# A change to a kernel

A Trainium2 kernel in Tile. Each change is traced through the code before it is run; then its result is given, and at the end why.

## The inputs

From the reference program:

~~~python
kernel_name = 'mk_adaln_d1_jaxref_r4_b07c2d'
_drawn_inputs = setup_inputs
def setup_inputs(seed: int=0):
    np.random.seed(seed)
    _w = jnp.asarray
    def _L0_attn_setup():
        import jax, jax.numpy as jnp
        import numpy as np
        B, P, D = (8, 256, 256)
        H, N = (16, 64)
        key = jax.random.key(seed)
        k1, k2, k3 = jax.random.split(key, 3)
        inputs = jax.random.normal(k1, (B, P, D), dtype=jnp.float32)
        w_qkv = jax.random.normal(k2, (H, 3, D, N), dtype=jnp.float32) * 0.05
        w_o = jax.random.normal(k3, (N * H, D), dtype=jnp.float32) * 0.05
        return {'inputs': inputs, 'w_qkv': w_qkv, 'w_o': w_o}
    _L0_attn_in = _L0_attn_setup()
    def _L0_ffn_setup():
        import jax, jax.numpy as jnp
        import numpy as np
        B, S, HID, DFF, E, K = (4, 512, 256, 1024, 8, 512)
        key = jax.random.key(seed)
        ks = jax.random.split(key, 4)
        sc_h = 1.0 / np.sqrt(HID)
        sc_f = 1.0 / np.sqrt(DFF)
        return {'x': jax.random.normal(ks[0], (B, S, HID), jnp.float32), 'router_w': jax.random.normal(ks[1], (HID, E), jnp.float32) * sc_h, 'router_b': jnp.zeros((E,), jnp.float32), 'w1': jax.random.normal(ks[2], (E, HID, DFF), jnp.float32) * sc_h, 'b1': jnp.zeros((E, DFF), jnp.float32), 'w2': jax.random.normal(ks[3], (E, DFF, HID), jnp.float32) * sc_f, 'b2': jnp.zeros((E, HID), jnp.float32)}
    _L0_ffn_in = _L0_ffn_setup()
    _L0_c = _w((lambda *s: np.random.randn(*s).astype(np.float32) * 0.05)(8, 256))
    _L0_wmod = _w((lambda *s: np.random.randn(*s).astype(np.float32) * 0.05)(256, 6 * 256) * 256 ** (-0.5))
    _d = {'L0_attn_inputs': _L0_attn_in['inputs'], 'L0_attn_w_qkv': _L0_attn_in['w_qkv'], 'L0_attn_w_o': _L0_attn_in['w_o'], 'L0_ffn_router_w': _L0_ffn_in['router_w'], 'L0_ffn_router_b': _L0_ffn_in['router_b'], 'L0_ffn_w1': _L0_ffn_in['w1'], 'L0_ffn_b1': _L0_ffn_in['b1'], 'L0_ffn_w2': _L0_ffn_in['w2'], 'L0_ffn_b2': _L0_ffn_in['b2'], 'L0_c': _L0_c, 'L0_wmod': _L0_wmod}
    _x0 = _d['L0_attn_inputs']
    _d['L0_attn_inputs'] = jax.random.normal(jax.random.fold_in(jax.random.key(seed), 1), (8, 1024, 256), dtype=_x0.dtype)
    del _x0
    return _d
def setup_inputs(seed=0):
    import zlib
    import numpy as np
    out = dict(_drawn_inputs(seed))
    spreads = {'L0_ffn_router_b': (0.0, 2.0), 'L0_ffn_b1': (0.0, 2.0), 'L0_ffn_b2': (0.0, 2.0)}
    factors = {'L0_attn_w_qkv': 3.036, 'L0_attn_w_o': 3.014}
    for name, (base, spread) in spreads.items():
        noise = np.random.default_rng([zlib.crc32(name.encode()), seed]).standard_normal(out[name].shape)
        drawn = base * np.exp(spread * noise) if base else spread * noise
        out[name] = jnp.asarray(drawn.astype(out[name].dtype))
    for name, factor in factors.items():
        out[name] = (out[name] * factor).astype(out[name].dtype)
    return out
~~~

## The kernel

This version passes the check below. Parts that the changes do not touch are left out, as marked.

~~~python
from contextlib import ExitStack
import concourse.bass as bass
import concourse.tile as tile
from concourse import mybir
from concourse._compat import with_exitstack
from concourse.masks import make_identity, make_upper_triangular
F32 = mybir.dt.float32
BF16 = mybir.dt.bfloat16
I32 = mybir.dt.int32
AF = mybir.ActivationFunctionType
ALU = mybir.AluOpType
AX = mybir.AxisListType
PSUM = bass.MemoryType.PSUM
DRAM = bass.MemoryType.DRAM
P = 128
EPS = 1e-5
@with_exitstack
def adaln_block(
    ctx: ExitStack,
    tc: tile.TileContext,
    x: bass.AP,
    w_qkv: bass.AP,
    w_o: bass.AP,
    router_w: bass.AP,
    router_b: bass.AP,
    w1: bass.AP,
    b1: bass.AP,
    w2: bass.AP,
    b2: bass.AP,
    c: bass.AP,
    wmod: bass.AP,
    out: bass.AP,
):
    nc = tc.nc
    B, S, D = x.shape
    H, _, _, N = w_qkv.shape
    E, _, F = w1.shape
    K = 512
    KC = D // P
    NT = S // P
    NTT = B * NT
    NP = H // 2
    QB = 512
    FC = F // P
    KT = K // P
    ROW = D + E
    scale = 1.0 / N**0.5
    const = ctx.enter_context(tc.tile_pool(name="const", bufs=1))
    dram = ctx.enter_context(tc.tile_pool(name="dram", bufs=1, space=DRAM))
    ident = const.tile([P, P], F32, name="ident")
    make_identity(nc, ident)
    ones = const.tile([P, P], F32, name="ones")
    nc.gpsimd.memset(ones, 1.0)
    mhalf = const.tile([P, 1], F32, name="mhalf")
    nc.gpsimd.memset(mhalf, -0.5)
    rw = const.tile([P, KC, E], F32, name="rw")
    nc.sync.dma_start(rw, router_w.rearrange("(k p) e -> p k e", p=P))
    rb = const.tile([P, E], F32, name="rb")
    nc.sync.dma_start(rb, router_b.rearrange("(o e) -> o e", o=1).to_broadcast([P, E]))
    ident_b = const.tile([P, P], BF16, name="ident_b")
    nc.vector.tensor_copy(ident_b, ident)
    three = const.tile([P, P], BF16, name="three")
# ... lines 63 to 65 left out
    b1_sb = const.tile([P, E, FC], F32, name="b1_sb")
    nc.sync.dma_start(b1_sb, b1.rearrange("e (f p) -> p e f", p=P))
    scores = const.tile([P, KT, E, NTT // KT], F32, name="scores")
    modT = const.tile([P, 2 * KC, B], F32, name="modT")
    mod_d = dram.tile([B, 3 * D], F32, name="mod_d")
    gb_d = dram.tile([B, D], F32, name="gb_d")
    rows_d = dram.tile([B * S, ROW], F32, name="rows_d")
    with tc.tile_pool(name="setup", bufs=1) as sp, tc.tile_pool(
        name="setup_ps", bufs=2, space=PSUM
    ) as spp:
        wm = sp.tile([P, KC, 6 * D], F32, name="wm")
        nc.sync.dma_start(wm, wmod.rearrange("(k p) m -> p k m", p=P))
        c_sb = sp.tile([B, D], F32, name="c_sb")
        nc.scalar.dma_start(c_sb, c)
        sig = sp.tile([B, D], F32, name="sig")
# ... lines 81 to 83 left out
        silu = sp.tile([B, D], F32, name="silu")
        nc.vector.tensor_mul(silu, c_sb, sig)
        sT = sp.tile([P, KC, B], F32, name="sT")
        for k in range(KC):
            pt = spp.tile([P, B], F32, tag="small", name=f"pt{k}")
            nc.tensor.transpose(pt, silu[:, k * P : (k + 1) * P], ident[:B, :B])
            nc.vector.tensor_copy(sT[:, k, :], pt)
        for m in range(2 * KC):
            pm = spp.tile([P, B], F32, tag="small", name=f"pm{m}")
            for k in range(KC):
                nc.tensor.matmul(
                    pm, wm[:, k, m * P : (m + 1) * P], sT[:, k, :],
                    start=(k == 0), stop=(k == KC - 1),
                )
            nc.vector.tensor_scalar_add(modT[:, m, :], pm, 1.0 if m >= KC else 0.0)
        mrow = sp.tile([B, 4 * D], F32, name="mrow")
        for h in range(2):
            pr = spp.tile([B, 2 * D], F32, tag="row", name=f"pr{h}")
# ... lines 102 to 108 left out
        for i in (0, 3):
            g = mrow[:, i * D : (i + 1) * D]
            sign = sp.tile([B, D], F32, name=f"sign{i}")
            nc.vector.tensor_scalar(sign, g, 0.0, 2.0, op0=ALU.is_ge, op1=ALU.mult)
            size = sp.tile([B, D], F32, name=f"size{i}")
# ... lines 114 to 118 left out
    def rstd_of(pool, mv, n, name):
        ve = pool.tile([P, n], F32, tag="ve", name=f"ve_{name}")
        nc.gpsimd.tensor_scalar(ve, mv[:, :, 1], EPS, 1.0, op0=ALU.add, op1=ALU.mult)
        rs = pool.tile([P, n], F32, tag="rs", name=f"rs_{name}")
        nc.gpsimd.tensor_tensor(rs, ve, mhalf[:, :1].to_broadcast([P, n]), ALU.pow)
        return rs
    def stats_of(pool, src, n, name):
        mv = pool.tile([P, n, nc.vector.BN_AGGR_DIM], F32, tag="mv", name=f"mv_{name}")
        for i in range(n):
            st = pool.tile([P, nc.vector.BN_STATS_DIM], F32, tag="st", name=f"st_{name}_{i}")
            nc.vector.bn_stats(st, src[:, i, :])
            nc.vector.bn_aggr(mv[:, i, :], st)
        return mv
    NSU = B * NP * 2
    PB = 16
    QH = QB // 2
    LAG = 6
    attn = ExitStack()
    wp = attn.enter_context(tc.tile_pool(name="wts", bufs=1))
    work = attn.enter_context(tc.tile_pool(name="work", bufs=2))
    small = attn.enter_context(tc.tile_pool(name="small", bufs=4))
    ps_s = attn.enter_context(tc.tile_pool(name="ps_s", bufs=2, space=PSUM))
    ps_b = attn.enter_context(tc.tile_pool(name="ps_b", bufs=1, space=PSUM))
    ps_av = attn.enter_context(tc.tile_pool(name="ps_av", bufs=1, space=PSUM))
    ps_m = attn.enter_context(tc.tile_pool(name="ps_m", bufs=1, space=PSUM))
    wq = wp.tile([P, KC, 3, H, N], F32, name="wq")
    wo = wp.tile([P, NP, D], F32, name="wo")
    parts_of = [wp.tile([P, 4, 2, N], BF16, name=f"parts{i}") for i in range(2)]
# ... lines 147 to 156 left out
    tops, turned, rows_of, less, probs, sums, avs = {}, {}, {}, {}, {}, {}, {}
    oT_d = [dram.tile([NP, P, S], F32, name=f"oT_d{b}") for b in range(B)]
    steps = {}
    def at(g, where, f, *args):
        steps.setdefault((g, where), []).append((f, args))
    def run(g, where):
        for f, args in steps.pop((g, where), ()):
            f(*args)
    ln_x = {}
    def ln_load(b, t):
        ln_x[b, t] = small.tile([P, 2, D], F32, tag="lnx", name=f"lnx{b}_{t}", bufs=2)
        nc.sync.dma_start(
            ln_x[b, t], x[b, 2 * t * P : (2 * t + 2) * P, :].rearrange("(i p) d -> p i d", p=P)
        )
    def ln_stats(b, t):
        ln_x[b, t] = ln_x[b, t], stats_of(small, ln_x[b, t], 2, f"a{b}_{t}")
    def ln_norm(b, t):
        xt, mv = ln_x[b, t]
        rs = rstd_of(small, mv, 2, f"a{b}_{t}")
        for i in range(2):
            nc.gpsimd.tensor_scalar(
                xt[:, i, :], xt[:, i, :], mv[:, i, 0:1], rs[:, i : i + 1],
                op0=ALU.subtract, op1=ALU.mult,
            )
    def ln_out(b, t):
        if t == 0:
            hTs[b] = work.tile([P, KC, S], F32, tag="hT", name=f"hT{b}")
        xt = ln_x.pop((b, t))[0]
        pt = ps_m.tile([P, KC, 2 * P], F32, tag="mm", name=f"ptx{b}_{t}")
# ... lines 186 to 199 left out
    def ln_task(b, t, g):
        at(g - 4, "load", ln_load, b, t)
        at(g - 2, "post", ln_stats, b, t)
        at(g - 1, "pool", ln_norm, b, t)
        at(g, "m2", ln_out, b, t)
    def qk_task(b, p, i):
        a, half = (1, i) if i < 2 else (0, i - 2)
        if half == 0:
            qks[b, p, a] = work.tile([P, S], F32, tag="qk"[a], name=f"qk{a}_{b}_{p}")
        pq = ps_m.tile([P, 512], F32, tag="mm", name=f"pq{b}_{p}_{i}")
# ... lines 210 to 220 left out
    def v_task(b, g, t):
        if t == 0:
            vs[b, g] = work.tile([P, NT, 4 * N], F32, tag="v", name=f"v{b}_{g}")
        pv = ps_m.tile([P, 2, 4 * N], F32, tag="mm", name=f"pv{b}_{g}_{t}")
# ... lines 225 to 234 left out
    def unit(u):
        return u // (2 * NP), u // 2 % NP, u % 2
    def scores_mm(u, c):
        b, p, h = unit(u)
        qt, kt = qks[b, p, 0], qks[b, p, 1]
        ps = ps_s.tile([P, 2, QB], F32, tag="s", name=f"s{u}_{c}")
        for j in range(2):
            r = slice(j * N, (j + 1) * N)
            nc.tensor.matmul(
                ps[:, j, :], kt[r, c * P : (c + 1) * P], qt[r, h * QB : (h + 1) * QB],
                start=True, stop=True,
            )
        return ps
    def scores_out(u, c, ps):
        probs[u, c] = work.tile([P, 2, QB], F32, tag="p", name=f"p{u}_{c}", bufs=PB)
        nc.scalar.copy(probs[u, c], ps)
        if c == 0:
            return
        if c == 1:
            tops[u] = work.tile([P, 2, QB], F32, tag="top", name=f"top{u}", bufs=1)
        nc.vector.tensor_tensor(tops[u], probs[u, 0] if c == 1 else tops[u], ps, ALU.max)
    def max_turn(u):
        top = tops.pop(u)
        turned[u] = ps_s.tile([P, 8, P], F32, tag="s", name=f"tt{u}")
        for j in range(2):
            for t in range(4):
                nc.tensor.transpose(
                    turned[u][:, 4 * j + t, :], top[:, j, t * P : (t + 1) * P], ident
                )
    def split_max(u):
        nm = ps_m.tile([P, 2, 8], F32, tag="mm", name=f"nm{u}")
        nc.vector.tensor_reduce(nm[:, 0, :], turned.pop(u), AX.X, ALU.max, negate=True)
        part = [
            parts_of[u % 2][:, :, :, i].rearrange("p t j -> p j t") for i in range(3)
        ]
        whole, rest = (nm[:, i, :].rearrange("p (j t) -> p j t", j=2) for i in range(2))
        nc.vector.tensor_copy(part[0], whole)
        nc.vector.tensor_sub(rest, whole, part[0])
        nc.vector.tensor_copy(part[1], rest)
        nc.vector.tensor_sub(part[2], rest, part[1])
    def max_rows(u):
        pn = ps_m.tile([P, QB], BF16, tag="mm", name=f"pn{u}")
        for t in range(4):
            for j in range(2):
                nc.tensor.transpose(
                    pn[j * N : (j + 1) * N, t * P : (t + 1) * P],
                    parts_of[u % 2][:, t, j, :], ident_b,
                )
        rows_of[u] = work.tile([P, QB], BF16, tag="nr", name=f"nr{u}")
        nc.scalar.copy(rows_of[u], pn)
    def max_spread(u):
        less[u] = ps_b.tile([P, 2, QB], F32, tag="less", name=f"less{u}")
        rows = rows_of.pop(u)
        for j in range(2):
            r = slice(j * N, (j + 1) * N)
            nc.tensor.matmul(less[u][:, j, :], three[r, :], rows[r, :], start=True, stop=True)
    def subtract(u, c):
        nc.vector.tensor_tensor(probs[u, c], probs[u, c], less[u], ALU.add)
    def exp_of(u, c):
        nc.scalar.activation(probs[u, c], probs[u, c], AF.Exp)
    def values_mm(u, c):
        b, p, h = unit(u)
        if c == 0:
            avs[u] = ps_av.tile([P, QB], F32, tag="av", name=f"av{u}")
        v, pT = vs[b, p // 2], probs[u, c]
        for j in range(2):
            hh = 2 * (p % 2) + j
            nc.tensor.matmul(
                avs[u][j * N : (j + 1) * N, :], v[:, c, hh * N : (hh + 1) * N], pT[:, j, :],
                start=(c == 0), stop=(c == NT - 1),
            )
    def values_out(u):
        b, p, h = unit(u)
        if h == 0:
            oTs[b, p] = work.tile([P, S], F32, tag="oT", name=f"oT{b}_{p}", bufs=2)
        nc.scalar.copy(oTs[b, p][:, h * QB : (h + 1) * QB], avs.pop(u))
    def add_up(u, i):
        pts = [probs.pop((u, 2 * i + k)) for k in range(2)]
        if i == 0:
            sums[u] = work.tile([P, 2, QB], F32, tag="acc", name=f"acc{u}")
            nc.gpsimd.tensor_tensor(sums[u], pts[0], pts[1], ALU.add)
        else:
            for pt in pts:
                nc.gpsimd.tensor_tensor(sums[u], sums[u], pt, ALU.add)
    den_d, rden_d = {}, {}
    at_hand = {(B - 1, p): None for p in (NP - 2, NP - 1)}
    def den_out(u):
        pd = ps_m.tile([P, QH], F32, tag="mm", name=f"pd{u}")
        den_mm(pd, sums.pop(u))
        den_store(u, pd)
    def den_mm(pd, src, start=True, stop=True):
        for j in range(2):
            for i in range(2):
                r = (2 * j + i) * 32
                nc.tensor.matmul(
                    pd[r : r + 32, :], ones[:, :32], src[:, j, i * QH : (i + 1) * QH],
                    start=start, stop=stop, tile_position=(0, r),
                )
    def den_store(u, pd):
        b, p, h = unit(u)
        den = small.tile([P, QH], F32, tag="den", name=f"den{u}", bufs=2)
        nc.scalar.copy(den, pd)
        if h == 0:
            den_d[b, p] = dram.tile([2, S], F32, name=f"den_d{b}_{p}")
        nc.sync.dma_start(
            den_d[b, p][:, h * QB : (h + 1) * QB].rearrange("j (i q) -> j i q", i=2),
            den[::32, :],
        )
    dens = {}
    def den_load(b, p):
        dens[b, p] = small.tile([P, 2 * S // P], F32, tag="dq", name=f"dq{b}_{p}", bufs=2)
        nc.sync.dma_start(
            dens[b, p], den_d.pop((b, p)).rearrange("j s -> (j s)").rearrange("(p c) -> p c", p=P)
        )
    def den_inv(b, p):
        nc.vector.reciprocal(dens[b, p], dens[b, p])
        rd = dram.tile([2, S], F32, name=f"rden_d{b}_{p}")
        nc.sync.dma_start(
            rd.rearrange("j s -> (j s)").rearrange("(p c) -> p c", p=P), dens.pop((b, p))
        )
        rden_d[b, p] = rd
    def den_spread(b, p):
        dens[b, p] = work.tile([P, S], F32, tag="rb", name=f"rb{b}_{p}", bufs=1)
        rd = rden_d.pop((b, p))
        for j in range(2):
            nc.sync.dma_start(
                dens[b, p][j * N : (j + 1) * N, :], rd[j : j + 1, :].to_broadcast([N, S])
            )
    def den_mul(b, p):
        oT = oTs.pop((b, p))
        if (b, p) == (B - 1, NP - 1):
            nc.vector.tensor_mul(oT, oT, dens.pop((b, p)))
        else:
            nc.gpsimd.tensor_tensor(oT, oT, dens.pop((b, p)), ALU.mult)
        if (b, p) in at_hand:
            at_hand[b, p] = oT
        else:
            nc.sync.dma_start(oT_d[b][p], oT)
    o_x, o_h, o_t = {}, {}, {}
    def out_load(b, t):
        if t == 0:
            mods[b] = work.tile([P, 3, D], F32, tag="mod", name=f"mod{b}", bufs=1)
# ... lines 377 to 380 left out
        o_x[b, t] = small.tile([P, 1, D], F32, tag="ox", name=f"ox{b}_{t}", bufs=3)
        nc.sync.dma_start(o_x[b, t][:, 0, :], x[b, t * P : (t + 1) * P, :])
        o_t[b, t] = work.tile([P, NP, P], F32, tag="ot", name=f"ot{b}_{t}")
        nc.sync.dma_start(
            o_t[b, t], oT_d[b][:, :, t * P : (t + 1) * P].rearrange("n p s -> p n s")
        )
    def out_proj(pool, b, t):
        n = f"{b}_{t}"
        po = pool.tile([P, D], F32, tag="mm", name=f"po{n}")
        ot = o_t.pop((b, t))
        for p in range(NP):
            for m in range(2):
                nc.tensor.matmul(
                    po[m * N : (m + 1) * N, :], ot[:, p, m * N : (m + 1) * N], wo[:, p, :],
                    start=(p == 0), stop=(p == NP - 1),
                )
        out_add(b, t, po)
    def out_add(b, t, po):
        n = f"{b}_{t}"
        x1 = o_x[b, t]
        tmp = small.tile([P, D], F32, tag="at", name=f"at{n}", bufs=2)
        nc.vector.tensor_mul(tmp, po, mods[b][:, 0, :])
        nc.vector.tensor_add(x1[:, 0, :], x1[:, 0, :], tmp)
        nc.sync.dma_start(out[b, t * P : (t + 1) * P, :], x1[:, 0, :])
        o_h[b, t] = stats_of(small, x1, 1, f"b{n}")
    def out_norm(b, t):
        n = f"{b}_{t}"
        mv = o_h[b, t]
        rs = rstd_of(small, mv, 1, f"b{n}")
        x1 = o_x.pop((b, t))[:, 0, :]
        row = small.tile([P, ROW], F32, tag="row", name=f"row{n}", bufs=6)
        h2 = row[:, :D]
        nc.gpsimd.tensor_scalar(
            h2, x1, mv[:, 0, 0:1], rs, op0=ALU.subtract, op1=ALU.mult
        )
        nc.gpsimd.tensor_mul(h2, h2, mods[b][:, 2, :])
        nc.gpsimd.tensor_add(h2, h2, mods[b][:, 1, :])
        o_h[b, t] = row
    def out_turn(pool, b, t, tag="mm"):
        n = f"{b}_{t}"
        pt = pool.tile([P, 2, KC, P], F32, tag=tag, name=f"pth{n}")
        for i in range(2):
            h2 = o_h[b, t + i]
            for k in range(KC):
                for m in range(2):
                    c0 = k * P + m * N
                    nc.tensor.matmul(
                        pt[m * N : (m + 1) * N, i, k, :], h2[:, c0 : c0 + N], ident,
                        start=True, stop=True,
                    )
        h2T = small.tile([P, 2, KC, P], F32, tag="h2T", name=f"h2T{n}", bufs=1)
        nc.scalar.copy(h2T, pt)
        o_x[b, t] = h2T
    def out_route(pool, b, t, tag="mm"):
        n = f"{b}_{t}"
        h2T = o_x.pop((b, t))
        pl = pool.tile([P, 2, E], F32, tag=tag, name=f"pl{n}")
        for i in range(2):
            for k in range(KC):
                for m in range(2):
                    nc.tensor.matmul(
                        pl[m * N : (m + 1) * N, i, :], h2T[:, i, k, m * N : (m + 1) * N],
                        rw[:, k, :], start=(k == 0), stop=(k == KC - 1),
                    )
        lg = small.tile([P, 2, E], F32, tag="lg", name=f"lg{n}")
        nc.vector.tensor_add(lg, pl, rb.unsqueeze(1).to_broadcast([P, 2, E]))
        nm = small.tile([P, 2], F32, tag="rnm", name=f"rnm{n}")
        nc.vector.tensor_reduce(nm, lg, AX.X, ALU.max, negate=True)
        o_x[b, t] = lg, nm
    def out_exp(b, t):
        n = f"{b}_{t}"
        lg, nm = o_x[b, t]
        ex = small.tile([P, 2, E], F32, tag="ex", name=f"ex{n}")
        for i in range(2):
            nc.scalar.activation(ex[:, i, :], lg[:, i, :], AF.Exp, bias=nm[:, i : i + 1])
        o_x[b, t] = ex
    def out_score(b, t):
        n = f"{b}_{t}"
        ex = o_x.pop((b, t))
        den = small.tile([P, 2], F32, tag="rden2", name=f"rd{n}")
        nc.vector.tensor_reduce(den, ex, AX.X, ALU.add)
        nc.vector.reciprocal(den, den)
        for i in range(2):
            row = o_h[b, t + i]
            nc.vector.tensor_scalar_mul(row[:, D:], ex[:, i, :], den[:, i : i + 1])
    def out_store(b, t):
        tt = b * NT + t
        for i in range(2):
            row = o_h.pop((b, t + i))
            ct, ci = divmod(tt + i, KT)
            nc.gpsimd.tensor_copy(scores[:, ci, :, ct], row[:, D:])
            nc.sync.dma_start(rows_d[(tt + i) * P : (tt + i + 1) * P, :], row)
    def last_load(t):
        b = B - 1
        o_t[b, t] = work.tile([P, NP - 2, P], F32, tag="p", name=f"ot{b}_{t}", bufs=PB)
        nc.sync.dma_start(
            o_t[b, t], oT_d[b][: NP - 2, :, t * P : (t + 1) * P].rearrange("n p s -> p n s")
        )
    taken = set()
    def free_slot(g):
        while g in taken or g % 4 == 0:
            g += 1
        taken.add(g)
        return g
    for t in range(NT // 2):
        ln_task(0, t, -23 + 3 * t)
    for b in range(B):
        for p in range(NP):
            P0 = 8 * (b * NP + p)
            for i, g in enumerate((-7, -6, -5, -2)):
                at(P0 + g, "m1", qk_task, b, p, i)
            if p % 2 == 0:
                for t, g in enumerate((-9, -3, -1, 5)):
                    at(P0 + g, "m1", v_task, b, p // 2, t)
            if (b, p) == (B - 1, NP - 1):
                continue
            at(P0 + 17, "load", den_load, b, p)
            at(P0 + 18, "post", den_inv, b, p)
            at(P0 + 19, "load", den_spread, b, p)
            at(P0 + 20, "pool", den_mul, b, p)
        if b + 1 < B:
            for t in range(NT):
                g = free_slot(64 * (b + 1) + 18 + 2 * t)
                at(g - 2, "load", out_load, b, t)
                at(g, "m2", out_proj, ps_m, b, t)
                at(g + 1, "pool", out_norm, b, t)
                if t % 2:
                    g = free_slot(g + 2)
                    at(g, "m2", out_turn, ps_m, b, t - 1)
                    g = free_slot(g + 1)
                    at(g, "m2", out_route, ps_m, b, t - 1)
                    at(g + 1, "post", out_exp, b, t - 1)
                    at(g + 2, "post", out_score, b, t - 1)
                    at(g + 3, "pool", out_store, b, t - 1)
            for t in range(NT // 2):
                ln_task(b + 1, t, free_slot(64 * b + (20 if b == 0 else 44) + 3 * t))
    for u in range(NSU):
        at(4 * u + 4, "m1", max_rows, u)
        if u < NSU - 1:
            at(4 * u + 12, "m2", den_out, u)
    for t in range(NT):
        at(4 * NSU + (3 if t < NT // 2 else 4), "load", last_load, t)
    with tc.manual_schedule():
        g = -28
        while g < 4 * NSU + LAG or steps:
            u, gm = divmod(g, 4)
            run(g, "load")
            if gm == 0 and 0 < u <= NSU:
                split_max(u - 1)
            if gm == 1 and 0 < u <= NSU:
                max_spread(u - 1)
            u1, gm1 = divmod(g - LAG + 1, 4)
            late = [(u1, 2 * gm1 + i) for i in range(2) if 0 <= u1 < NSU]
            for uc in late:
                subtract(*uc)
            if 0 <= u < NSU:
                for c in (2 * gm, 2 * gm + 1):
# ... lines 538 to 543 left out
            if 0 <= u1 < NSU:
                for c in (2 * gm1, 2 * gm1 + 1):
                    values_mm(u1, c)
                    if u1 == NSU - 1:
                        if c == 0:
                            pd_last = ps_s.tile([P, QH], F32, tag="s", name="pd_last")
# ... lines 550 to 564 left out
        mods[b] = work.tile([P, 3, D], F32, tag="mod", name=f"mod{b}", bufs=1)
        nc.sync.dma_start(
            mods[b].rearrange("p m d -> p (m d)"), mod_d[b : b + 1, :].to_broadcast([P, 3 * D])
        )
        for i in range(2):
            xs = work.tile([P, 4, D], F32, tag="p", name=f"xs{i}", bufs=PB)
            nc.sync.dma_start(
                xs, x[b, i * 4 * P : (i + 1) * 4 * P, :].rearrange("(t p) d -> p t d", p=P)
            )
# ... lines 574 to 576 left out
        for pool, tag, n in (
            (ps_s, "s", 2), (ps_b, "less", 2), (ps_m, "mm", 1), (ps_av, "av", 1), (ps_s, "s", 2)
        ):
            po = pool.tile([P, n, 512], F32, tag=tag, name=f"po_last{len(pos)}")
            pos += [po[:, i, :D] for i in range(n)]
        def add_pair(t, p, src):
            for m in range(2):
                nc.tensor.matmul(
                    pos[t][m * N : (m + 1) * N, :], src[:, m * N : (m + 1) * N],
                    wo[:, p, :], start=(p == 0), stop=(p == NP - 1),
                )
        for t in range(NT):
            for p in range(NP - 1):
                if p < NP - 2:
                    add_pair(t, p, o_t[b, t][:, p, :])
                else:
                    add_pair(t, p, at_hand[b, p][:, t * P : (t + 1) * P])
        den_mul(b, NP - 1)
        for s in range(NT + 5):
            if s < NT:
                add_pair(s, NP - 1, at_hand[b, NP - 1][:, s * P : (s + 1) * P])
                out_add(b, s, pos[s])
                out_norm(b, s)
            if s % 2 == 0 and 2 <= s < NT + 2:
                out_turn(*((ps_s, b, 0, "s") if s == 2 else (ps_m, b, s - 2)))
            if s % 2 and 3 <= s < NT + 3:
                out_route(ps_b, b, s - 3, tag="less")
                out_exp(b, s - 3)
            if s % 2 == 0 and 4 <= s < NT + 4:
                out_score(b, s - 4)
                out_store(b, s - 4)
    assert not steps, sorted(steps)
    attn.close()
    wts = ctx.enter_context(tc.tile_pool(name="ewts", bufs=4))
    ex_w = {}
    def load_expert(e):
        w1_sb = wts.tile([P, KC, F], F32, tag="w1", name=f"w1_{e}")
        nc.sync.dma_start(w1_sb, w1[e].rearrange("(k p) f -> p k f", p=P))
        w2_sb = wts.tile([P, FC, D], F32, tag="w2", name=f"w2_{e}")
        nc.scalar.dma_start(w2_sb, w2[e].rearrange("(f p) d -> p f d", p=P))
        ex_w[e] = w1_sb, w2_sb
    for e in range(4):
        load_expert(e)
    rt = ctx.enter_context(tc.tile_pool(name="route", bufs=1))
    C = NTT // KT
    lo = rt.tile([P, KT, E, C], I32, name="lo")
    hi = rt.tile([P, KT, E, C], I32, name="hi")
    iota_lo = rt.tile([P, P], F32, name="iota_lo")
    iota_hi = rt.tile([P, KT], F32, name="iota_hi")
    part = rt.tile([P, 1], F32, name="part")
    first = rt.tile([P, KT, C], F32, name="first")
    b2_sb = rt.tile([P, E, D], F32, name="b2_sb")
    nc.sync.dma_start(
        b2_sb.rearrange("p e d -> p (e d)"),
        b2.rearrange("(o e) d -> o (e d)", o=1).to_broadcast([P, E * D]),
    )
    with tc.tile_pool(name="search", bufs=2) as se, tc.tile_pool(
        name="pos", bufs=1
    ) as po_, tc.tile_pool(name="se_ps", bufs=2, space=PSUM) as sps, tc.tile_pool(
        name="pos_ps", bufs=1, space=PSUM
    ) as pps:
        for dst, pattern, mult in (
            (iota_lo, [[1, P]], 0), (iota_hi, [[1, KT]], 0), (part, [[0, 1]], 1),
            (first, [[P, KT], [P * KT, C]], 0),
        ):
            i = po_.tile(list(dst.shape), I32, name=f"i_{dst.name}")
            nc.gpsimd.iota(i, pattern=pattern, base=0, channel_multiplier=mult)
            nc.gpsimd.tensor_copy(dst, i)
        whole = po_.tile([P, E, C], F32, name="whole")
        nc.gpsimd.memset(whole, 1.0)
        for base, sign in ((0, 1), (C - 1, -1)):
            nc.gpsimd.affine_select(
                out=whole, in_=whole, pattern=[[-sign * C, E], [0, C]], base=base,
                channel_multiplier=sign, compare_op=ALU.is_ge, fill=0.0,
            )
        whole = whole.rearrange("p e c -> p (e c)")
        earlier = po_.tile([P, P], F32, name="earlier")
        make_upper_triangular(nc, earlier, 1.0, diag=False)
        nc.gpsimd.tensor_mul(earlier, earlier, whole)
        zeros = po_.tile([P, K], F32, name="zeros")
        nc.gpsimd.memset(zeros, 0.0)
        quarter = po_.tile([P, 4], I32, name="quarter")
        nc.gpsimd.iota(quarter, pattern=[[1, 4]], base=0, channel_multiplier=0)
        steps_of = po_.tile([P, 16, 4], I32, name="steps_of")
        nc.gpsimd.memset(steps_of, 0)
        for s in range(15):
            nc.vector.tensor_scalar(
                steps_of[:, s, :], quarter, 28 - 2 * s, None, op0=ALU.logical_shift_left
            )
        p_sc = pps.tile([P, KT, P], F32, name="p_sc")
        for i in range(KT):
            nc.tensor.transpose(
                p_sc[:, i, :], scores[:, i].rearrange("p e c -> p (e c)"), ident
            )
        sc = po_.tile([P, K], F32, name="sc")
        nc.vector.tensor_copy(sc, p_sc.rearrange("p i t -> p (i t)"))
        cand = se.tile([P, 4], I32, tag="cand", name="cand")
        nc.vector.tensor_copy(cand, steps_of[:, 0, :])
        for s in range(15):
            bit = 28 - 2 * s
            cnt = se.tile([P, 3], F32, tag="cnt", name=f"cnt{s}")
            for k in range(3):
                above = se.tile([P, K], F32, tag="above", name=f"above{s}_{k}")
                nc.vector.tensor_scalar(
                    above, sc, cand.bitcast(F32)[:, k + 1 : k + 2], 0.0,
                    op0=ALU.is_ge, op1=ALU.add, accum_out=cnt[:, k : k + 1],
                )
            pc = sps.tile([P, 3], F32, tag="pc", name=f"pc{s}")
            nc.tensor.matmul(pc, whole, cnt, start=True, stop=True)
            base = se.tile([P, 4], I32, tag="base", name=f"base{s}")
            nc.vector.tensor_tensor(
                base, cand[:, :1].to_broadcast([P, 4]), steps_of[:, s + 1, :], ALU.bitwise_or
            )
            ge = se.tile([P, 3], F32, tag="ge", name=f"ge{s}")
            num = se.tile([P, 1], F32, tag="num", name=f"num{s}")
            nc.vector.tensor_scalar(
                ge, pc, float(K), 0.0, op0=ALU.is_ge, op1=ALU.add, accum_out=num
            )
            inc = se.tile([P, 1], I32, tag="inc", name=f"inc{s}")
            nc.vector.tensor_scalar(inc, num, float(1 << bit), None, op0=ALU.mult)
            cand = se.tile([P, 4], I32, tag="cand", name=f"cand{s}")
# ... lines 698 to 701 left out
        gt = po_.tile([P, K], F32, name="gt")
        eq = po_.tile([P, K], F32, name="eq")
        n2 = po_.tile([P, 2], F32, name="n2")
# ... lines 705 to 708 left out
        p_n = pps.tile([P, 2], F32, name="p_n")
        nc.tensor.matmul(p_n[:, 1:2], earlier, n2[:, 1:2], start=True, stop=True)
        nc.tensor.matmul(p_n[:, 0:1], whole, n2[:, 0:1], start=True, stop=True)
        up = po_.tile([P, K], F32, name="up")
        nc.vector.tensor_tensor_scan(up, zeros, eq, 0.0, ALU.add, ALU.add)
        rest = po_.tile([P, 1], F32, name="rest")
        nc.vector.tensor_scalar(rest, p_n[:, 0:1], -1.0, float(K), op0=ALU.mult, op1=ALU.add)
        nc.vector.tensor_sub(rest, rest, p_n[:, 1:2])
        nc.vector.scalar_tensor_tensor(eq, up, rest, eq, op0=ALU.is_le, op1=ALU.mult)
        nc.vector.tensor_add(gt, gt, eq)
        nc.vector.tensor_tensor_scan(up, zeros, gt, 0.0, ALU.add, ALU.add)
        p_up = pps.tile([P, 1], F32, name="p_up")
        nc.tensor.matmul(p_up, earlier, up[:, K - 1 :], start=True, stop=True)
        off = po_.tile([P, 1], F32, name="off")
        nc.vector.tensor_copy(off, p_up)
        nc.vector.scalar_tensor_tensor(up, up, off, gt, op0=ALU.add, op1=ALU.mult)
        p_no = pps.tile([P, KT, P], F32, name="p_no")
        for i in range(KT):
            nc.tensor.transpose(p_no[:, i, :], up[:, i * P : (i + 1) * P], ident)
        slot = po_.tile([P, KT, E, C], I32, name="slot")
        nc.vector.tensor_scalar_add(
            slot, p_no.rearrange("p i (e c) -> p i e c", e=E), -1.0
        )
        nc.vector.tensor_single_scalar(lo, slot, P - 1, op=ALU.bitwise_and)
        nc.vector.tensor_single_scalar(
            hi, slot, P.bit_length() - 1, op=ALU.arith_shift_right
        )
    ew = ctx.enter_context(tc.tile_pool(name="ework", bufs=2))
    ps_ids = ctx.enter_context(tc.tile_pool(name="ps_ids", bufs=1, space=PSUM))
    ps_x = ctx.enter_context(tc.tile_pool(name="ps_x", bufs=2, space=PSUM))
    ps_h = ctx.enter_context(tc.tile_pool(name="ps_h", bufs=3, space=PSUM))
    ps_o = ctx.enter_context(tc.tile_pool(name="ps_o", bufs=2, space=PSUM))
    out_rows = out.rearrange("b s d -> (b s) d")
    chosen = {}
    def choose(e):
        pi = ps_ids.tile([P, 2 * KT], F32, tag="pi", name=f"pi{e}")
        at_hi = ew.tile([P, KT, C, KT], F32, tag="at_hi", name=f"at_hi{e}")
        nc.vector.tensor_tensor(
            at_hi, hi[:, :, e, :].unsqueeze(3).to_broadcast([P, KT, C, KT]),
            iota_hi.unsqueeze(1).unsqueeze(1).to_broadcast([P, KT, C, KT]), ALU.is_equal,
        )
        ids = ew.tile([P, KT, C, 2 * KT], BF16, tag="ids", name=f"ids{e}")
        nc.vector.tensor_tensor(
            ids[:, :, :, :KT], at_hi, first.unsqueeze(3).to_broadcast([P, KT, C, KT]), ALU.mult
        )
        nc.vector.tensor_scalar(ids[:, :, :, KT:], at_hi, part, None, op0=ALU.mult)
        for i in range(KT):
            hot = ew.tile([P, C, P], BF16, tag="hot", name=f"hot{e}_{i}")
            nc.vector.tensor_tensor(
                hot,
                iota_lo.unsqueeze(1).to_broadcast([P, C, P]),
                lo[:, i, e, :].unsqueeze(2).to_broadcast([P, C, P]),
                ALU.is_equal,
            )
            for c_ in range(C):
                nc.tensor.matmul(
                    pi, hot[:, c_, :], ids[:, i, c_, :],
                    start=(i == 0 and c_ == 0), stop=(i == KT - 1 and c_ == C - 1),
                )
        parts = ew.tile([P, 2 * KT], F32, tag="parts", name=f"parts{e}")
        nc.vector.tensor_copy(parts, pi)
        tok = ew.tile([P, KT], I32, tag="tok", name=f"tok{e}")
        nc.vector.tensor_add(tok, parts[:, :KT], parts[:, KT:])
        bat = ew.tile([P, KT], I32, tag="bat", name=f"bat{e}")
        nc.vector.tensor_single_scalar(
            bat, tok, S.bit_length() - 1, op=ALU.arith_shift_right
        )
        rows, gbs = [], []
        for j in range(KT):
            row = ew.tile([P, ROW], F32, tag=f"row{j}", name=f"erow{e}_{j}")
            nc.gpsimd.indirect_dma_start(
                out=row, out_offset=None, in_=rows_d,
                in_offset=bass.IndirectOffsetOnAxis(ap=tok[:, j : j + 1], axis=0),
            )
            rows.append(row)
        for j in range(KT):
            gb = ew.tile([P, D], F32, tag=f"gb{j}", name=f"gb{e}_{j}")
            nc.gpsimd.indirect_dma_start(
                out=gb, out_offset=None, in_=gb_d,
                in_offset=bass.IndirectOffsetOnAxis(ap=bat[:, j : j + 1], axis=0),
            )
            gbs.append(gb)
        chosen[e] = tok, rows, gbs
    def expert(e):
        tok, rows, gbs = chosen.pop(e)
        w1_sb, w2_sb = ex_w.pop(e)
        xT = ew.tile([P, KC, K], F32, tag="xT", name=f"xT{e}")
        for k in range(KC):
            px = ps_x.tile([P, K], F32, tag="px", name=f"px{e}_{k}")
            for j in range(KT):
                nc.tensor.transpose(
                    px[:, j * P : (j + 1) * P], rows[j][:, k * P : (k + 1) * P], ident
                )
            nc.vector.tensor_copy(xT[:, k, :], px)
        h1 = ew.tile([P, FC, K], F32, tag="h1", name=f"h1_{e}")
        for f in range(FC):
            ph = ps_h.tile([P, K], F32, tag="ph", name=f"ph{e}_{f}")
            for k in range(KC):
                nc.tensor.matmul(
                    ph, w1_sb[:, k, f * P : (f + 1) * P], xT[:, k, :],
                    start=(k == 0), stop=(k == KC - 1),
                )
            nc.scalar.activation(h1[:, f, :], ph, AF.Relu, bias=b1_sb[:, e, f : f + 1])
        for j in range(KT):
            po = ps_o.tile([P, D], F32, tag="po", name=f"peo{e}_{j}")
            for f in range(FC):
                nc.tensor.matmul(
                    po, h1[:, f, j * P : (j + 1) * P], w2_sb[:, f, :],
                    start=(f == 0), stop=(f == FC - 1),
                )
            eo = ew.tile([P, D], F32, tag="eo", name=f"eo{e}_{j}", bufs=4)
            nc.vector.tensor_add(eo, po, b2_sb[:, e, :])
            nc.vector.scalar_tensor_tensor(
                eo, eo, rows[j][:, D + e : D + e + 1], gbs[j], op0=ALU.mult, op1=ALU.mult
            )
            nc.gpsimd.indirect_dma_start(
                out=out_rows,
                out_offset=bass.IndirectOffsetOnAxis(ap=tok[:, j : j + 1], axis=0),
                in_=eo, in_offset=None, compute_op=ALU.add,
            )
    choose(0)
    for e in range(E):
        if e + 1 < E:
            choose(e + 1)
        expert(e)
        if e + 4 < E:
            load_expert(e + 4)
_INS = [
# ... lines 837 to 839 left out
_OUTS = [((8, 1024, 256), "float32")]
def kernel(**inputs):
# ... lines 842 to 848 left out
    for name in _INS:
        a = _np.ascontiguousarray(inputs[name])
        arrays[f"in_{name}_dram"] = a
        args.append(nc.dram_tensor(f"in_{name}_dram", a.shape, _mybir.dt.from_np(a.dtype), kind="ExternalInput").ap())
    for i, (shape, dtype) in enumerate(_OUTS):
        dt = _mybir.dt.from_np(_np.dtype(dtype))
        args.append(nc.dram_tensor(f"out_{i}_dram", shape, dt, kind="ExternalOutput").ap())
    with _tile.TileContext(nc) as tc:
        adaln_block(tc, *args)
    r = _run(nc, [arrays], core_ids=[0])
# ... lines 859 to 861 left out
~~~

## The check

Each version is built for the chip and then run in the instruction-level simulator with its race detector on. The run must end, and the outputs must be finite and agree with the reference within bounds. A version can fail by a data race, a semaphore race, a deadlock, NaN or inf, wrong values, a read of memory that it has not written, or a refusal by the build. The simulator fills memory that was never written with NaN and refuses most reads of bytes that still belong to an earlier tile. Tile gives a tile its slot at its first write; tiles of one tag take their slots in the order in which the code first writes them, while other ready work may be reordered; a deadlock over slots is found when the kernel is built. The race detector takes semaphore waits and drains, with what follows from them, as order. Queue order serves between TensorE's matmuls and transposes, except in the row-tile case below; on another engine it does not order a compute instruction's write after an earlier compute instruction's read, whatever the distance. It also counts as data races, when nothing orders them, two engines on one PSUM bank and 32-partition quadrant, reads included; two matmuls from different row tiles of one tiling mode into one bank and quadrant; and two Pool instructions in which different Q7 cores both read or both write the same 16 partitions, the cores being counted from each operand's start partition. A wait on an engine's compute instruction covers its earlier compute instructions. Most reads of SBUF or PSUM bytes last written under another tensor's name are refused, padding included.

## Change 1, to the kernel above

~~~diff
--- before.py
+++ after.py
@@ -44,6 +44,7 @@
     FC = F // P
     KT = K // P
     ROW = D + E
+    WIDE = ROW + D
     scale = 1.0 / N**0.5
     const = ctx.enter_context(tc.tile_pool(name="const", bufs=1))
     dram = ctx.enter_context(tc.tile_pool(name="dram", bufs=1, space=DRAM))
@@ -67,9 +68,16 @@
     nc.sync.dma_start(b1_sb, b1.rearrange("e (f p) -> p e f", p=P))
     scores = const.tile([P, KT, E, NTT // KT], F32, name="scores")
     modT = const.tile([P, 2 * KC, B], F32, name="modT")
+    steps_of = const.tile([P, 16, 4], I32, name="steps_of")
+    nc.gpsimd.memset(steps_of, 0)
+    nc.gpsimd.iota(steps_of[:, 14, :], pattern=[[1, 4]], base=0, channel_multiplier=0)
+    for s in range(14):
+        nc.vector.tensor_scalar(
+            steps_of[:, s, :], steps_of[:, 14, :], 28 - 2 * s, None, op0=ALU.logical_shift_left
+        )
     mod_d = dram.tile([B, 3 * D], F32, name="mod_d")
     gb_d = dram.tile([B, D], F32, name="gb_d")
-    rows_d = dram.tile([B * S, ROW], F32, name="rows_d")
+    rows_d = dram.tile([B * S, WIDE], F32, name="rows_d")
     with tc.tile_pool(name="setup", bufs=1) as sp, tc.tile_pool(
         name="setup_ps", bufs=2, space=PSUM
     ) as spp:
@@ -410,9 +418,8 @@
         x1 = o_x.pop((b, t))[:, 0, :]
         row = small.tile([P, ROW], F32, tag="row", name=f"row{n}", bufs=6)
         h2 = row[:, :D]
-        nc.gpsimd.tensor_scalar(
-            h2, x1, mv[:, 0, 0:1], rs, op0=ALU.subtract, op1=ALU.mult
-        )
+        eng = nc.vector if b == B - 1 else nc.gpsimd
+        eng.tensor_scalar(h2, x1, mv[:, 0, 0:1], rs, op0=ALU.subtract, op1=ALU.mult)
         nc.gpsimd.tensor_mul(h2, h2, mods[b][:, 2, :])
         nc.gpsimd.tensor_add(h2, h2, mods[b][:, 1, :])
         o_h[b, t] = row
@@ -469,7 +476,11 @@
             row = o_h.pop((b, t + i))
             ct, ci = divmod(tt + i, KT)
             nc.gpsimd.tensor_copy(scores[:, ci, :, ct], row[:, D:])
-            nc.sync.dma_start(rows_d[(tt + i) * P : (tt + i + 1) * P, :], row)
+            nc.sync.dma_start(rows_d[(tt + i) * P : (tt + i + 1) * P, :ROW], row)
+    def gates(b):
+        nc.sync.dma_start(
+            rows_d[b * S : (b + 1) * S, ROW:], gb_d[b : b + 1, :].to_broadcast([S, D])
+        )
     def last_load(t):
         b = B - 1
         o_t[b, t] = work.tile([P, NP - 2, P], F32, tag="p", name=f"ot{b}_{t}", bufs=PB)
@@ -518,6 +529,8 @@
         at(4 * u + 4, "m1", max_rows, u)
         if u < NSU - 1:
             at(4 * u + 12, "m2", den_out, u)
+    for b in range(B):
+        at(64 * b + 30, "load", gates, b)
     for t in range(NT):
         at(4 * NSU + (3 if t < NT // 2 else 4), "load", last_load, t)
     with tc.manual_schedule():
@@ -592,19 +605,20 @@
                 else:
                     add_pair(t, p, at_hand[b, p][:, t * P : (t + 1) * P])
         den_mul(b, NP - 1)
+        for t in range(NT):
+            add_pair(t, NP - 1, at_hand[b, NP - 1][:, t * P : (t + 1) * P])
         for s in range(NT + 5):
             if s < NT:
-                add_pair(s, NP - 1, at_hand[b, NP - 1][:, s * P : (s + 1) * P])
                 out_add(b, s, pos[s])
-                out_norm(b, s)
+            if 1 <= s < NT + 1:
+                out_norm(b, s - 1)
             if s % 2 == 0 and 2 <= s < NT + 2:
                 out_turn(*((ps_s, b, 0, "s") if s == 2 else (ps_m, b, s - 2)))
+                out_route(ps_b, b, s - 2, tag="less")
+                out_exp(b, s - 2)
             if s % 2 and 3 <= s < NT + 3:
-                out_route(ps_b, b, s - 3, tag="less")
-                out_exp(b, s - 3)
-            if s % 2 == 0 and 4 <= s < NT + 4:
-                out_score(b, s - 4)
-                out_store(b, s - 4)
+                out_score(b, s - 3)
+                out_store(b, s - 3)
     assert not steps, sorted(steps)
     attn.close()
     wts = ctx.enter_context(tc.tile_pool(name="ewts", bufs=4))
@@ -655,14 +669,6 @@
         nc.gpsimd.tensor_mul(earlier, earlier, whole)
         zeros = po_.tile([P, K], F32, name="zeros")
         nc.gpsimd.memset(zeros, 0.0)
-        quarter = po_.tile([P, 4], I32, name="quarter")
-        nc.gpsimd.iota(quarter, pattern=[[1, 4]], base=0, channel_multiplier=0)
-        steps_of = po_.tile([P, 16, 4], I32, name="steps_of")
-        nc.gpsimd.memset(steps_of, 0)
-        for s in range(15):
-            nc.vector.tensor_scalar(
-                steps_of[:, s, :], quarter, 28 - 2 * s, None, op0=ALU.logical_shift_left
-            )
         p_sc = pps.tile([P, KT, P], F32, name="p_sc")
         for i in range(KT):
             nc.tensor.transpose(
@@ -740,8 +746,7 @@
     ps_o = ctx.enter_context(tc.tile_pool(name="ps_o", bufs=2, space=PSUM))
     out_rows = out.rearrange("b s d -> (b s) d")
     chosen = {}
-    def choose(e):
-        pi = ps_ids.tile([P, 2 * KT], F32, tag="pi", name=f"pi{e}")
+    def entries(e):
         at_hi = ew.tile([P, KT, C, KT], F32, tag="at_hi", name=f"at_hi{e}")
         nc.vector.tensor_tensor(
             at_hi, hi[:, :, e, :].unsqueeze(3).to_broadcast([P, KT, C, KT]),
@@ -752,46 +757,38 @@
             ids[:, :, :, :KT], at_hi, first.unsqueeze(3).to_broadcast([P, KT, C, KT]), ALU.mult
         )
         nc.vector.tensor_scalar(ids[:, :, :, KT:], at_hi, part, None, op0=ALU.mult)
-        for i in range(KT):
-            hot = ew.tile([P, C, P], BF16, tag="hot", name=f"hot{e}_{i}")
-            nc.vector.tensor_tensor(
-                hot,
-                iota_lo.unsqueeze(1).to_broadcast([P, C, P]),
-                lo[:, i, e, :].unsqueeze(2).to_broadcast([P, C, P]),
-                ALU.is_equal,
-            )
-            for c_ in range(C):
-                nc.tensor.matmul(
-                    pi, hot[:, c_, :], ids[:, i, c_, :],
-                    start=(i == 0 and c_ == 0), stop=(i == KT - 1 and c_ == C - 1),
-                )
+        chosen[e] = ids, ps_ids.tile([P, 2 * KT], F32, tag="pi", name=f"pi{e}")
+    def choose(e, i):
+        ids, pi = chosen[e]
+        hot = ew.tile([P, C, P], BF16, tag="hot", name=f"hot{e}_{i}")
+        nc.vector.tensor_tensor(
+            hot,
+            iota_lo.unsqueeze(1).to_broadcast([P, C, P]),
+            lo[:, i, e, :].unsqueeze(2).to_broadcast([P, C, P]),
+            ALU.is_equal,
+        )
+        for c_ in range(C):
+            nc.tensor.matmul(
+                pi, hot[:, c_, :], ids[:, i, c_, :],
+                start=(i == 0 and c_ == 0), stop=(i == KT - 1 and c_ == C - 1),
+            )
+    def gather(e):
+        pi = chosen[e][1]
         parts = ew.tile([P, 2 * KT], F32, tag="parts", name=f"parts{e}")
         nc.vector.tensor_copy(parts, pi)
         tok = ew.tile([P, KT], I32, tag="tok", name=f"tok{e}")
         nc.vector.tensor_add(tok, parts[:, :KT], parts[:, KT:])
-        bat = ew.tile([P, KT], I32, tag="bat", name=f"bat{e}")
-        nc.vector.tensor_single_scalar(
-            bat, tok, S.bit_length() - 1, op=ALU.arith_shift_right
-        )
-        rows, gbs = [], []
+        rows = []
         for j in range(KT):
-            row = ew.tile([P, ROW], F32, tag=f"row{j}", name=f"erow{e}_{j}")
+            row = ew.tile([P, WIDE], F32, tag=f"row{j}", name=f"erow{e}_{j}")
             nc.gpsimd.indirect_dma_start(
                 out=row, out_offset=None, in_=rows_d,
                 in_offset=bass.IndirectOffsetOnAxis(ap=tok[:, j : j + 1], axis=0),
             )
             rows.append(row)
-        for j in range(KT):
-            gb = ew.tile([P, D], F32, tag=f"gb{j}", name=f"gb{e}_{j}")
-            nc.gpsimd.indirect_dma_start(
-                out=gb, out_offset=None, in_=gb_d,
-                in_offset=bass.IndirectOffsetOnAxis(ap=bat[:, j : j + 1], axis=0),
-            )
-            gbs.append(gb)
-        chosen[e] = tok, rows, gbs
-    def expert(e):
-        tok, rows, gbs = chosen.pop(e)
-        w1_sb, w2_sb = ex_w.pop(e)
+        chosen[e] = tok, rows
+    def turn(e):
+        tok, rows = chosen[e]
         xT = ew.tile([P, KC, K], F32, tag="xT", name=f"xT{e}")
         for k in range(KC):
             px = ps_x.tile([P, K], F32, tag="px", name=f"px{e}_{k}")
@@ -801,38 +798,56 @@
                 )
             nc.vector.tensor_copy(xT[:, k, :], px)
         h1 = ew.tile([P, FC, K], F32, tag="h1", name=f"h1_{e}")
+        chosen[e] = tok, rows, xT, h1
+    def inner(e, f):
+        tok, rows, xT, h1 = chosen[e]
+        ph = ps_h.tile([P, K], F32, tag="ph", name=f"ph{e}_{f}")
+        for k in range(KC):
+            nc.tensor.matmul(
+                ph, ex_w[e][0][:, k, f * P : (f + 1) * P], xT[:, k, :],
+                start=(k == 0), stop=(k == KC - 1),
+            )
+        nc.scalar.activation(h1[:, f, :], ph, AF.Relu, bias=b1_sb[:, e, f : f + 1])
+    def outer(e, j):
+        tok, rows, xT, h1 = chosen[e]
+        po = ps_o.tile([P, D], F32, tag="po", name=f"peo{e}_{j}")
         for f in range(FC):
-            ph = ps_h.tile([P, K], F32, tag="ph", name=f"ph{e}_{f}")
-            for k in range(KC):
-                nc.tensor.matmul(
-                    ph, w1_sb[:, k, f * P : (f + 1) * P], xT[:, k, :],
-                    start=(k == 0), stop=(k == KC - 1),
-                )
-            nc.scalar.activation(h1[:, f, :], ph, AF.Relu, bias=b1_sb[:, e, f : f + 1])
-        for j in range(KT):
-            po = ps_o.tile([P, D], F32, tag="po", name=f"peo{e}_{j}")
+            nc.tensor.matmul(
+                po, h1[:, f, j * P : (j + 1) * P], ex_w[e][1][:, f, :],
+                start=(f == 0), stop=(f == FC - 1),
+            )
+        eo = ew.tile([P, D], F32, tag="eo", name=f"eo{e}_{j}", bufs=4)
+        nc.vector.tensor_add(eo, po, b2_sb[:, e, :])
+        nc.vector.scalar_tensor_tensor(
+            eo, eo, rows[j][:, D + e : D + e + 1], rows[j][:, ROW:], op0=ALU.mult, op1=ALU.mult
+        )
+        nc.gpsimd.indirect_dma_start(
+            out=out_rows,
+            out_offset=bass.IndirectOffsetOnAxis(ap=tok[:, j : j + 1], axis=0),
+            in_=eo, in_offset=None, compute_op=ALU.add,
+        )
+    with tc.manual_schedule():
+        entries(0)
+        for i in range(KT):
+            choose(0, i)
+        gather(0)
+        turn(0)
+        for e in range(E):
+            more = e + 1 < E
+            if more:
+                entries(e + 1)
             for f in range(FC):
-                nc.tensor.matmul(
-                    po, h1[:, f, j * P : (j + 1) * P], w2_sb[:, f, :],
-                    start=(f == 0), stop=(f == FC - 1),
-                )
-            eo = ew.tile([P, D], F32, tag="eo", name=f"eo{e}_{j}", bufs=4)
-            nc.vector.tensor_add(eo, po, b2_sb[:, e, :])
-            nc.vector.scalar_tensor_tensor(
-                eo, eo, rows[j][:, D + e : D + e + 1], gbs[j], op0=ALU.mult, op1=ALU.mult
-            )
-            nc.gpsimd.indirect_dma_start(
-                out=out_rows,
-                out_offset=bass.IndirectOffsetOnAxis(ap=tok[:, j : j + 1], axis=0),
-                in_=eo, in_offset=None, compute_op=ALU.add,
-            )
-    choose(0)
-    for e in range(E):
-        if e + 1 < E:
-            choose(e + 1)
-        expert(e)
-        if e + 4 < E:
-            load_expert(e + 4)
+                inner(e, f)
+                if more and f in (1, 3, 4, 6):
+                    choose(e + 1, (1, 3, 4, 6).index(f))
+            if more:
+                gather(e + 1)
+            for j in range(KT):
+                outer(e, j)
+                if more and j == 2:
+                    turn(e + 1)
+            if e + 4 < E:
+                load_expert(e + 4)
 _INS = [
     "L0_attn_inputs", "L0_attn_w_qkv", "L0_attn_w_o", "L0_ffn_router_w", "L0_ffn_router_b",
     "L0_ffn_w1", "L0_ffn_b1", "L0_ffn_w2", "L0_ffn_b2", "L0_c", "L0_wmod",
~~~

### Trace

1. Hunks in order.
 - `WIDE = ROW + D` = 264 + 256 = 520.
 - `steps_of` moves to pool `const` (256 bytes per partition), with a Pool memset, a Pool iota into row 14 and 14 Vector shifts. `rows_d` widens to 520 columns.
 - `out_norm`: the first op goes to Vector for b = 7.
 - `out_store` writes `[:ROW]`. New `gates(b)` is a DRAM to DRAM DMA into `[ROW:]`, set at step 64b+30, "load".
 - Tail loop: all `add_pair(t, 7, ..)` are hoisted before the loop. `out_norm` lags by one. `out_route` and `out_exp` move from odd s ≥ 3 to even s ≥ 2. `out_score` and `out_store` move to odd s. PSUM tags "s", "less", "mm", "av".
 - Search: `quarter` and the old `steps_of` are removed.
 - Experts: `choose` and `expert` are split into `entries`, `choose`, `gather`, `turn`, `inner`, `outer` under `tc.manual_schedule()`. The `gb` and `bat` tiles are gone and rows are 520 wide.

2. `steps_of` values. Before, row s = quarter << (28 - 2s) for s = 0..14, with row 14 shifted by 0, and row 15 = 0. Now row 14 is the iota itself, rows 0..13 are shifted by 28..2, and row 15 stays 0 from the memset. The readers are `steps_of[:, 0, :]` and `steps_of[:, s + 1, :]` up to s = 14, which is row 15. Memset and iota are both on Pool from partition 0, so each core overwrites only its own 16 partitions. The Vector shifts read row 14 across engines, so Tile places a wait. Same values, same name.

3. Does 256 bytes more in `const` still fit while the attention pools are open? Bytes per partition, padded to 32:
 - const: ident 512, ones 512, mhalf 32, rw 64, rb 32, ident_b 256, three 256, b1_sb 256, scores 2048, modT 128 = 4096; now 4352.
 - wts: 24576 + 8192 + 2×1024 = 34816.
 - work: hT 16384, q and k 16384, v 16384, p 65536, top 4096, nr 2048, acc 8192, oT 8192, rb 4096, mod 3072, ot 8192 = 152576.
 - small: lnx 4096, mv 128, st 128, ve 128, rs 128, den 2048, dq 128, ox 3072, at 2048, row 6336, h2T 2048, lg 256, rnm 128, ex 256, rden2 128 = 21056.
 The sum is 212800. The Trainium skill's SBUF page gives 224 KiB less a 16 KiB scratch, which is 212992. The printed tiles just fit. Lines 147 to 156 and parts of `ln_out`, `qk_task` and `v_task` are left out; any tile there cannot be counted, so this stays a small open risk.

4. `out_norm` on Vector: `h2`, `x1`, `mv[:, 0, 0:1]` and `rs` are all fp32 in SBUF, with two pointer scalars of one dtype. This is legal. The Pool multiply that follows reads `h2` across engines and gets a wait.

5. `gates(b)`: the source `gb_d` is written in setup (its lines are partly left out, but the old code gathered from it too). The destination is rows b·1024..+1023, columns 264..519. `out_store` writes columns 0..263, so the two are disjoint. The last run is at 64·7+30 = 478, below 4·128+6, so every column is written before the gathers read `rows_d`.

6. Tail, PSUM slots. The list `(ps_s, "s", 2), (ps_b, "less", 2), (ps_m, "mm", 1), (ps_av, "av", 1), (ps_s, "s", 2)` gives: po_last0 = pos[0], pos[1]; po_last1 = pos[2], pos[3], in the single "less" slot (`ps_b` has bufs=1); po_last2 = pos[4]; po_last3 = pos[5]; po_last4 = pos[6], pos[7]. All matmuls into them are now done before the s loop; each slot is freed only after its `out_add` reads.

7. Trips by hand.
 - s = 0: out_add(0).
 - s = 1: out_add(1), out_norm(0).
 - s = 2: out_add(2), out_norm(1), then `out_turn(ps_s, b, 0, "s")`. That takes po_last0's slot, whose readers out_add(0) and out_add(1) are already issued. Rows o_h[0] and o_h[1] are both normed. Fine.
 - Still s = 2: `out_route(ps_b, b, 0, tag="less")` makes `pl`, first written by TensorE. Is its slot free? It belongs to po_last1, whose accessors include `nc.vector.tensor_mul(tmp, po, mods[b][:, 0, :])` with po = pos[3]. That is out_add(3), issued at s = 3.

8. Follow the wait. The `pl` matmuls need the "less" slot, so they wait for out_add(3)'s multiply on Vector. At s = 2, on Vector, `nc.vector.tensor_add(lg, pl, ...)` is written ahead of out_add(3) and needs the `pl` matmuls. These lines sit at the indentation of the `with tc.manual_schedule():` body, so Vector keeps the written order: lg add, then out_add(3). TensorE waits for out_add(3), out_add(3) stands behind the lg add, and the lg add waits for TensorE. The circle is closed.

9. Could `pl` sit in the half that pos[2] has finished with? `pl` is [128, 2, 8] and needs one bank, but the slot is one tile's worth, two banks, and its release depends on every accessor of po_last1. With bufs=1 there is no second slot. In the old order `out_route` first ran at s = 3, after out_add(3), so all readers of po_last1 were ahead of it. The removed line `if s % 2 and 3 <= s` carried that order.

10. Remaining tail trips: at s = 4, `out_turn(ps_m, ..)` needs pos[4], read by out_add(4) earlier in the same trip; this is fine. At s = 4, `out_route` would reuse "less" after pl0, which the lg add reads; fine. The last trip that does work is s = 9, with out_score(6) and out_store(6). Rows: norm(s-1) fills at most 3 of the 6 slots before a store.

11. Experts. Choose(e+1, 0..3) runs at f = 1, 3, 4, 6; gather(e+1) copies `pi` before the next expert's first write of it, so one `pi` buffer serves. `row{j}`, `xT`, `h1` and `ids` have two buffers, and expert e-1 is finished when e+1 writes them. Expert 0 is fully set up before the loop, and expert 7 skips the `more` parts. The row offsets are scores at 256+e and the gate at 264..519, the same gate row as the old `gb`. load_expert(e+4) follows the last use of e's weights. No fault is seen here.

12. Weighing. The slot circle at s = 2 on "less" rests on printed lines and holds on every schedule that keeps Vector's written order. It is found when the kernel is built. The tight SBUF sum is only a possible refusal. The forecast is a deadlock over the "less" slot between `out_route` for t = 0 and `out_add` for t = 3.

Verdict before the run: it deadlocks (chance of passing: 5 in 100).

### Result

The version deadlocked.

~~~text
DeadlockException: Deadlock detected!
Tile pl7_0_24378 (needed by I-24379, InstMatmult from kernel.py::448) is waiting for a slot of tag 'less' of pool 'ps_b' (bufs=1); all of that tag's slots are held by po_last2_24194.
If the tiles on a line above must be live at the same time, raise bufs= for their tag or give some of them another tag.
  line 871, in kernel: with _tile.TileContext(nc) as tc:
~~~

## Trying a fix

Steps 7 and 8 found this fault: pl7_0 is the `pl` of `out_route` at s = 2, and po_last2, which holds the one 'less' slot, is what step 6 numbers po_last1. The repair needs a slot free by then: tag "s", released by the `h2T` copy.

~~~diff
--- before.py
+++ after.py
@@ -615,5 +615,5 @@
             if s % 2 == 0 and 2 <= s < NT + 2:
                 out_turn(*((ps_s, b, 0, "s") if s == 2 else (ps_m, b, s - 2)))
-                out_route(ps_b, b, s - 2, tag="less")
+                out_route(*((ps_s, b, 0, "s") if s == 2 else (ps_b, b, s - 2, "less")))
                 out_exp(b, s - 2)
             if s % 2 and 3 <= s < NT + 3:
~~~

At s = 2 `pl` now waits only for `nc.scalar.copy(h2T, pt)`, which its own matmuls need anyway, while the other "s" slot stays with pos[6] and pos[7]. From s = 4 on, out_add(2) and out_add(3) precede the route, so "less" is free. No space is added. What remains is what the deadlock may have hidden: the reordered expert phase, whose slots all count out. Chance of passing: 82 in 100.

The patched version passed the check.

The run confirms that the circle over the "less" slot is gone and that the SBUF sum and the reordered expert phase pass as built; the patched version was not run on a chip. The patch cures the fault for the check and keeps the earlier route and exp. It gives up the one tag for routing: the first `pl` goes through `ps_s`. Running `out_route` and `out_exp` on odd s would mend it too.

## Why change 1 failed

The deciding rule stands in the check's text: a tile gets its slot at its first write. With `bufs=1` a tag has one slot, and it is not free until the last reader of its holder is done. Before the change `out_route` first ran at s = 3, behind `out_add(b, s, pos[s])` of the same trip, so on Vector the written order that `tc.manual_schedule()` keeps had the last reader ahead of the lg add, which needs the new write.

On a chip. The build stops while the instructions are being ordered, so no program exists and nothing reaches a chip.

The trace in hindsight. Steps 7 and 8 decided it.

Step 6 is false in "po_last1 = pos[2], pos[3]": the name uses `len(pos)`, so the five tiles are po_last0, po_last2, po_last4, po_last5 and po_last6. Steps 7 and 9 repeat it in "It belongs to po_last1" and "every accessor of po_last1". Step 9 is false in "The removed line `if s % 2 and 3 <= s`": that line stays, and the `out_route` and `out_exp` calls under it were moved.

Step 3 recounts to 212800, just within the page's about 208 KiB, but rests on left-out lines. The patched version keeps `steps_of` in `const`, so its build settles that doubt.

To carry over. When a change moves a tile's first write earlier inside `tc.manual_schedule()`, find the tiles that then hold the slots of its tag. If all of that tag's slots are held, at least one of them must be able to finish first: none of its remaining uses, through the last index that it carries, may stand in the written order of its engine behind an instruction that needs the new tile. With `bufs=1` there is only one such holder.
